# A change to a kernel

A Trainium2 kernel in raw Bass. Each change is traced through the code before it is run; then its result is given, and at the end why.

## The inputs

From the reference program:

~~~python
kernel_name = 'mk_seq_preln_d1_jaxref_r4_762ed8'
~~~

The reference program's inputs, by name, type and shape:

~~~text
L0_attn_x: float32 [8, 512, 256]
L0_attn_fWin: float32 [256, 1160]
L0_attn_fconvw: float32 [4, 1, 640]
L0_attn_fconvb: float32 [640]
L0_attn_fdtb: float32 [8]
L0_attn_fAlog: float32 [8]
L0_attn_fD: float32 [8]
L0_attn_fnormw: float32 [512]
L0_attn_fWout: float32 [512, 256]
L0_attn_bWin: float32 [256, 1160]
L0_attn_bconvw: float32 [4, 1, 640]
L0_attn_bconvb: float32 [640]
L0_attn_bdtb: float32 [8]
L0_attn_bAlog: float32 [8]
L0_attn_bD: float32 [8]
L0_attn_bnormw: float32 [512]
L0_attn_bWout: float32 [512, 256]
L0_attn_Wo: float32 [512, 256]
L0_attn_bo: float32 [256]
L0_ffn_W: float32 [256, 256]
L0_ffn_b: float32 [256]
L0_ffn_V_r: float32 [256, 32]
L0_ffn_C: float32 [256, 32]
~~~

## The kernel

This version passes the check below. Parts that the changes do not touch are left out, as marked.

~~~python
from contextlib import ExitStack
import concourse.bass as bass
from concourse import mybir
F32 = mybir.dt.float32
F32R = mybir.dt.float32r
ALU = mybir.AluOpType
ACT = mybir.ActivationFunctionType
P = 128
NB, T, D = 8, 512, 256
DI, NS, NH, HP = 512, 64, 8, 64
KW = 4
DPROJ = 2 * DI + 2 * NS + NH
Q = 128
NC = T // Q
KD = D // P
KI = DI // P
RANK = 32
EPS = 1e-5
A_FLOOR = -88.0
PIECES = 3
# ... lines 21 to 32 stand in the diff
LAST = ["1bt", "1x0", "1x1", "1x2", "1x3", "1s0", "1s1", "0ss", "0o0", "0o1", "1s2", "1o0", "1o1"]
assert len(LOOP) % 2 == 0
def misc_use(phase, it, name):
    if phase == "start":
        n = START.index(name)
# ... lines 38 to 43 left out
def build(nc, x, consts, selcol, win, convw, convb, dtb, alog, dskip, normw, woutT, wo, bo, ffT, ffb, vrT, cT, out):
    with ExitStack() as ctx:
        def sb(name, shape, dt=F32):
            return ctx.enter_context(nc.sbuf_tensor(name, shape, dt))
        def sem(name):
            return ctx.enter_context(nc.semaphore(name))
        cst = sb("cst", [P, 4, P])
# ... lines 51 to 53 left out
        w_hi = sb("w_hi", [P, 2, KD, DPROJ - NH], F32R)
        w_lo = sb("w_lo", [P, 2, KD, DPROJ - NH], F32R)
# ... lines 56 to 61 left out
        dsk = sb("dsk", [P, 2, KI])
        nw = sb("nw", [P, 2, KI])
        wc = sb("wc", [P, 2, KI, D])
        wff = sb("wff", [P, KD, D])
        bo_sb = sb("bo_sb", [P, D])
        ffb_sb = sb("ffb_sb", [P, D])
        xin = sb("xin", [P, NC, D])
        xres = sb("xres", [P, NC, D])
# ... lines 70 to 91 left out
        ot = sb("ot", [P, NC, D])
# ... lines 93 to 109 left out
        bs = sb("bs", [P, NH, T])
# ... lines 111 to 113 left out
        yg = sb("yg", [P, 2, KI, T])
        sq = sb("sq", [P, 2, T])
        sqsum = sb("sqsum", [P, T])
        flat = "p a t -> p (a t)"
        NW = DPROJ - NH
# ... lines 119 to 129 stand in the diff
        pj, py, mi = banks("pj", 3), banks("py", 2), banks("mi", 2)
        gm, = banks("gm", 1)
        tail_t, tail_f = [pj[1], pj[2], py[1], gm], [py[0], pj[0], mi[0], mi[1]]
        def ring(name, n=2):
            return [sem(f"{name}_full{i}") for i in range(n)], [sem(f"{name}_free{i}") for i in range(n)]
        pj_full, pj_free = ring("pj", 3)
        py_full, py_free = ring("py")
        mi_full, mi_free = ring("mi")
        (passed, i_loaded, c_loaded, v_loaded, f_loaded, setup_done, wdt_hi_ready, wdt_lo_ready, a_exp, x_loaded,
# ... lines 139 to 142 left out
         otb_ready, out_stored) = (sem(n) for n in (
            "passed i_loaded c_loaded v_loaded f_loaded setup_done wdt_hi_ready wdt_lo_ready a_exp x_loaded "
            "ln1_stats ln1_mv ln1_ve ln1_rstd xn_ready xnt_hi_ready xres_ready na_ready e_ready u_ready ln_ready "
            "r_ready al_ready s_ready wd_ready w_ready conv_first bc_ready "
            "xs_ready xw_ready m_ready c2_ready hs_ready yg_ready sq_step sqsum_ready ms_ready rms_ready "
            "ln2_stats ln2_mv ln2_ve ln2_rstd xn2_ready otb_ready out_stored").split())
        last_sq = sem("last_sq")
        du_ready, dd_ready, rq_ready, r1_ready, r2_ready = (sem(n) for n in "du_ready dd_ready rq_ready r1_ready r2_ready".split())
        dt_ready, adt_ready = [sem("dt_ready_f"), sem("dt_ready_b")], [sem("adt_ready_f"), sem("adt_ready_b")]
        res_step = sem("res_step")
        end_ready = sem("end_ready")
        rows_stored, decays_ready, decays_stored = sem("rows_stored"), sem("decays_ready"), sem("decays_stored")
        bs_loaded = [sem(f"bs_loaded{p}") for p in range(KI)]
        es_loaded = [sem(f"es_loaded{p}") for p in range(KI)]
        rows_dram = nc.dram_tensor("rows_dram", (2, 2, NH, T), F32, kind="Internal").ap()
        sq_added = sem("sq_added")
        decayed, bounded = sem("decayed"), sem("bounded")
        gm_full, gm_ready = sem("gm_full"), sem("gm_ready")
        conv_step = [None, sem("conv_step1"), sem("conv_step2")]
        end_mixed, end_sums, end_ms, end_rms, end_res, end_stats, end_mv, end_var, end_rstd, end_shift = (sem(n) for n in (
            "end_mixed end_sums end_ms end_rms end_res end_stats end_mv end_var end_rstd end_shift").split())
# ... lines 164 to 174 stand in the diff
            return n % 3, b * (2 * NT // 3) + n // 3
        def py_use(b, d, p):
            n = KI * d + p
            return n % 2, b * KI + n // 2
        def alone(eng):
            eng.sem_inc(passed, 1)
# ... lines 181 to 218 stand in the diff
                    sp.dma_start(dst, bcm[NS:P, d, :]).then_inc(cc_loaded[d], 16)
            def put_rows(phase, it, b, d):
                bank, used = misc_use(phase, it, f"{d}ST")
                sp.wait_ge(mi_free[bank], used + 2)
                alone(sp)
                for c in range(NC):
                    sp.dma_start(rows_dram[d, 0, :, Q * c:Q * c + Q], s_rows[NH * c:NH * c + NH, d, 0, :]).then_inc(rows_stored, 16)
            def put_decays(b, d):
                sp.wait_ge(decays_ready, 2 * b + d + 1)
                alone(sp)
                for c in range(NC):
                    sp.dma_start(rows_dram[d, 1, :, Q * c:Q * c + Q], s_rows[NH * c:NH * c + NH, d, 1, :]).then_inc(decays_stored, 16)
            def pair_done(b, d, p):
                if not (isinstance(b, int) and b == d == 0):
                    bank, used = py_use(b - 1 + d, 1 - d, p)
# ... lines 234 to 239 stand in the diff
                pair_done(b, d, p)
                sp.dma_start(bs[:, 2 * p:2 * p + 2, :], rows_dram[d, 0, 2 * p:2 * p + 2, :].partition_broadcast(P)).then_inc(bs_loaded[p], 16)
            def repeat_decays(b, d, p):
# ... lines 243 to 246 left out
                for e2 in range(2):
                    sp.dma_start(es[HP * e2:HP * e2 + HP, p, LATER[d]],
                                 rows_dram[d, 1, 2 * p + e2, LATER[d]].partition_broadcast(HP)).then_inc(es_loaded[p], 16)
            def store(phase, it, b, c):
                bank, used = misc_use(phase, it, f"f{c}")
                sp.wait_ge(mi_free[bank], used + 2)
                alone(sp)
                sp.dma_start(out[b, Q * c:Q * c + Q, :], ot[:, c, :]).then_inc(out_stored, 16)
            def load_x(phase, it, b):
                bank, used = misc_use(phase, it, "a1")
                sp.wait_ge(mi_full[bank], used + 1)
                alone(sp)
                sp.dma_start(xin[:], x[b].rearrange("(c p) d -> p c d", p=P)).then_inc(x_loaded, 16)
            def load_residual(b):
                sp.wait_ge(xn2_ready, NC * b)
# ... lines 262 to 293 stand in the diff
                put_rows("loop", it, it + 1, 0)
                copy_c(it + 1, 0)
                repeat_heads(it + 1, 0, 0)
                put_decays(it + 1, 0)
                repeat_heads(it + 1, 0, 1)
# ... lines 299 to 312 left out
                copy_c(it + 1, 1)
                repeat_heads(it + 1, 1, 1)
                repeat_decays(it + 1, 1, 0)
                repeat_decays(it + 1, 1, 1)
                repeat_heads(it + 1, 1, 2)
# ... lines 318 to 323 stand in the diff
            for c in range(NC):
                sp.wait_ge(end_out, c + 1)
                sp.dma_start(out[NB - 1, Q * c:Q * c + Q, :], ot[:, c, :]).then_inc(out_stored, 16)
            sp.wait_ge(out_stored, 16 * NC * NB + 1)
        @block.tensor
        def _(pe):
            def misc(phase, it, name):
                bank, used = misc_use(phase, it, name)
                pe.wait_ge(mi_free[bank], used + 1)
                return mi[bank], mi_full[bank]
            def fold(n):
                if n == 0:
                    pe.wait_ge(g_loaded, 16 * 6)
# ... lines 337 to 346 left out
            def norm_transposed(phase, it, b):
# ... lines 348 to 353 left out
            def released(phase, it, name):
                bank, used = misc_use(phase, it, name)
                pe.wait_ge(mi_free[bank], used + 2)
            def wait_xnt(phase, it):
                for k in range(KD):
                    released(phase, it, f"a{k}")
                alone(pe)
            def three_passes(ps, hi, lo):
                for k in range(KD):
                    pe.matmul(ps[:], hi(k), xnt_hi[:, k, :], start=(k == 0), stop=False)
                    pe.matmul(ps[:], hi(k), xnt_lo[:, k, :], start=False, stop=False)
                    mm = pe.matmul(ps[:], lo(k), xnt_hi[:, k, :], start=False, stop=(k == KD - 1))
# ... lines 366 to 378 stand in the diff
                    mm = pe.matmul(ps[:], wdt_both[:, k, :], xnt_lo[:, k, :], start=False, stop=(k == KD - 1))
                mm.then_inc(full, 1)
            def dt_transposed(phase, it):
                released(phase, it, "dtm")
# ... lines 383 to 388 left out
            def sums(phase, it, b, d):
# ... lines 390 to 394 left out
            def s_transposed(phase, it, b, d):
                released(phase, it, f"{d}S")
                ps, full = misc(phase, it, f"{d}ST")
                alone(pe)
                pe.transpose(ps[0:NCH, 0:Q], s_all[:, d, 0].rearrange("p c h -> p (c h)"), ident).then_inc(full, 1)
# ... lines 400 to 518 left out
            def reversed_scan(phase, it, b, nxt):
# ... lines 520 to 565 left out
                if more:
                    project(nxt, 0, 6)
                if not more:
                    last_sums(b, 0)
                if more:
# ... lines 571 to 595 stand in the diff
                state(phase, it, b, 0, 1)
                state(phase, it, b, 0, 2)
# ... lines 598 to 610 stand in the diff
                sums(phase, it, b, 1)
                intra(b, 0, 1)
                project(b, 1, 3)
                s_transposed(phase, it, b, 1)
# ... lines 615 to 627 stand in the diff
                    feed(phase, it, 0)
                    feed(phase, it, 1)
# ... lines 630 to 634 left out
                    feed(phase, it, 3)
                inter(phase, it, b, 0, 3)
# ... lines 637 to 659 stand in the diff
                forward_scan("loop", it, it + 1, it)
# ... lines 661 to 683 left out
        def _(act):
            def misc(phase, it, name):
# ... lines 686 to 695 stand in the diff
                nc.scalar.activation(wdt_both[:], wdt, ACT.Copy).then_inc(wdt_hi_ready, 1)
                act.wait_ge(v_loaded, 16 * 8)
                nc.scalar.activation(arow[:], arow[:], ACT.Exp).then_inc(a_exp, 1)
            def fold(n):
                d, t = divmod(n, KI)
                if n == 0:
                    act.wait_ge(f_loaded, 16 * 8)
                ps, free = misc("start", 0, f"w{n}")
                nc.scalar.activation(wc[:, d, t, :], ps[:, 0:D], ACT.Copy, scale=nw[:, d, t:t + 1]).then_inc(free, 1)
            def norm_high(phase, it, k):
                ps, _ = misc(phase, it, f"a{k}")
                nc.scalar.activation(xnt_hi[:, k, :], ps[:], ACT.Copy).then_inc(xnt_hi_ready, 1)
            def dt_bias(phase, it):
                if phase == "loop":
                    act.wait_ge(out_stored, 16 * NC * it + 1)
                ps, free = misc(phase, it, "dtm")
                nc.scalar.activation(dt_t, ps[0:4 * NH, :], ACT.Identity, bias=dtb_sb[:, 0:1]).then_inc(free, 1)
            def soft_exp(b):
                act.wait_ge(na_ready, b + 1)
                nc.scalar.activation(e[:], na[:], ACT.Exp).then_inc(e_ready, 1)
            def soft_log(b):
                act.wait_ge(u_ready, b + 1)
                nc.scalar.activation(lnu[:], u1[:], ACT.Ln).then_inc(ln_ready, 1)
            def row_copy(phase, it, d):
                ps, free = misc(phase, it, f"{d}ST")
                nc.scalar.activation(s_rows[:, d, 0, :], ps[0:NCH, 0:Q], ACT.Copy).then_inc(free, 1)
            def row_decays(phase, it, d):
                bank, used = misc_use(phase, it, f"{d}ST")
                act.wait_ge(mi_free[bank], used + 2)
                nc.scalar.activation(s_rows[:, d, 1, :], s_rows[:, d, 0, :], ACT.Exp).then_inc(decays_ready, 1)
            def conv_start(b, d, t):
# ... lines 727 to 733 left out
            def conv_end(b, d, t):
# ... lines 735 to 740 left out
            def gate(b, d, t):
                bank, used = pj_use(b, d, t)
                act.wait_ge(pj_full[bank], used + 1)
                nc.scalar.activation(sz[:, d, t - NCONV, :], pj[bank][:], ACT.Silu).then_inc(pj_free[bank], 1)
# ... lines 745 to 759 left out
            def decay(b, d, h):
                act.wait_ge(bounded, NH * (2 * b + d) + h + 1)
                nc.scalar.activation(bs[:, h, :], bs[:, h, :], ACT.Exp, scale=-1.0).then_inc(decayed, 1)
            def square(phase, it, b, d, t):
                u = 2 * b + d
                act.wait_ge(yg_ready, KI * u + t + 1)
                if t == 0 and phase == "loop":
                    bank, used = misc_use(phase, it, f"{1 - d}ss")
                    act.wait_ge(mi_full[bank], used + 1)
# ... lines 769 to 773 left out
                nc.scalar.activation(to, yg[:, d, t, :], ACT.Square).then_inc(sq_step, 1)
# ... lines 775 to 778 left out
            def norm1_scale(b, c):
                act.wait_ge(ln1_shift, b + 1)
                nc.scalar.activation(xin[:, c, :], xin[:, c, :], ACT.Identity, bias=shift1[:, c:c + 1],
                                     scale=rstd1[:, c:c + 1]).then_inc(xn_ready, 1)
# ... lines 783 to 789 left out
            def last_square(b, t):
                act.wait_ge(yg_ready, KI * (2 * b + 1) + t + 1)
                nc.scalar.activation(last_squares[:, t, :], yg[:, 1, t, :], ACT.Square).then_inc(last_sq, 1)
# ... lines 793 to 796 left out
            def last_copy(c):
# ... lines 798 to 800 left out
                nc.scalar.activation(xn2t[:, c % 2], tail_t[c][:, 0:D].rearrange("p (k n) -> p k n", k=KD),
                                     ACT.Copy).then_inc(end_copied, 1)
            def conv_ends(b, d, *tiles):
                for t in tiles:
                    conv_end(b, d, t)
            def gates(b, d, *tiles):
                for t in tiles:
                    gate(b, d, t)
            def reversed_scan(phase, it, b, nxt):
# ... lines 810 to 858 left out
                if more:
# ... lines 860 to 867 left out
                    gate(nxt, 0, 7)
# ... lines 869 to 871 left out
                    square(phase, it, b, 1, 3)
# ... lines 873 to 898 stand in the diff
                bound(b, 0, 3)
# ... lines 900 to 912 stand in the diff
                conv_start(b, 1, 3)
                row_copy(phase, it, 1)
# ... lines 915 to 921 left out
                row_decays(phase, it, 1)
# ... lines 923 to 931 stand in the diff
                    norm1_scale(b + 1, 0)
                    norm1_scale(b + 1, 1)
                conv_start(b, 1, 4)
                conv_end(b, 1, 1)
# ... lines 936 to 939 left out
                conv_end(b, 1, 2)
                conv_end(b, 1, 3)
                gate(b, 1, 5)
                gate(b, 1, 6)
# ... lines 944 to 968 stand in the diff
                forward_scan("loop", it, it + 1)
# ... lines 970 to 978 left out
        def _(dve):
            for s in (*pj_free, *py_free, *mi_free):
                dve.sem_inc(s, 1)
            for s in (m_ready, c2_ready):
                dve.sem_inc(s, 2)
            dve.sem_inc(out_stored, 1)
            def misc(phase, it, name):
                bank, used = misc_use(phase, it, name)
                dve.wait_ge(mi_full[bank], used + 1)
                return mi[bank], mi_free[bank]
            def setup():
                dve.memset(wdt[:, :, 2 * NH:P], 0.0)
                dve.memset(dtb_sb[:], 0.0)
                dve.memset(halves[:], -0.5).then_inc(setup_done, 1)
# ... lines 993 to 1003 stand in the diff
                                  ALU.subtract).then_inc(wdt_lo_ready, 1)
                dve.wait_ge(a_exp, 1)
                dve.tensor_scalar(abc[:], arow[:].unsqueeze(1).broadcast_to([P, NC, 2 * NH]), -1.0, None,
                                  ALU.mult)
            def fold_ffn():
# ... lines 1009 to 1015 stand in the diff
                alone(dve)
                dve.bn_aggr(mv1[:, c, :], st1[:, c, :]).then_inc(ln1_mv, 1)
            def norm_low(phase, it, b, k):
                ps, free = misc(phase, it, f"a{k}")
                dve.wait_ge(xnt_hi_ready, KD * b + k + 1)
                dve.tensor_tensor(xnt_lo[:, k, :], ps[:], xnt_hi[:, k, :].bitcast(F32), ALU.subtract).then_inc(free, 1)
            def soft_in(phase, it):
                ps, free = misc(phase, it, "dtt")
                parts = ps[:, 0:4 * NCH].rearrange("p (c l n) -> p c n l", c=NC, l=2)
                dve.tensor_reduce(v[:], parts, mybir.AxisListType.X, ALU.add).then_inc(free, 1)
            def soft_abs(phase, it):
                bank, used = misc_use(phase, it, "dtt")
                dve.wait_ge(mi_free[bank], used + 2)
                dve.scalar_tensor_tensor(na[:], v[:], -1.0, v[:], ALU.mult, ALU.min).then_inc(na_ready, 1)
            def soft_one(b):
                dve.wait_ge(e_ready, b + 1)
                dve.tensor_scalar(u1[:], e[:], 1.0, None, ALU.add).then_inc(u_ready, 1)
            def soft_du(b):
                dve.wait_ge(u_ready, b + 1)
                dve.tensor_scalar(du[:], u1[:], -1.0, None, ALU.add).then_inc(du_ready, 1)
            def soft_dd(b):
                dve.wait_ge(du_ready, b + 1)
                dve.scalar_tensor_tensor(dd[:], du[:], 0.0, du[:], ALU.is_equal, ALU.add).then_inc(dd_ready, 1)
            def soft_rq(b):
                dve.wait_ge(dd_ready, b + 1)
                dve.reciprocal(rq[:], dd[:]).then_inc(rq_ready, 1)
            def soft_ratio(b):
                dve.wait_ge(ln_ready, b + 1)
                dve.wait_ge(rq_ready, b + 1)
                dve.tensor_tensor(r1[:], lnu[:], rq[:], ALU.mult).then_inc(r1_ready, 1)
            def soft_fill(b):
                dve.wait_ge(r1_ready, b + 1)
                dve.scalar_tensor_tensor(r2[:], du[:], 0.0, r1[:], ALU.is_equal, ALU.add).then_inc(r2_ready, 1)
            def soft_log1p(b):
                dve.wait_ge(r2_ready, b + 1)
                dve.tensor_tensor(r3[:], r2[:], e[:], ALU.mult).then_inc(r_ready, 1)
            def dt_value(b, d):
                cols = slice(NH * d, NH * d + NH)
                dve.wait_ge(r_ready, b + 1)
                dve.scalar_tensor_tensor(dt[:, d], v[:, :, cols], 0.0, r3[:, :, cols], ALU.max, ALU.add).then_inc(dt_ready[d], 1)
            def dt_decay(b, d):
                cols = slice(NH * d, NH * d + NH)
                dve.wait_ge(dt_ready[d], b + 1)
                dve.tensor_tensor(adt[:, d], dt[:, d], abc[:, :, cols], ALU.mult).then_inc(adt_ready[d], 1)
            def dt_floor(b, d):
                dve.wait_ge(adt_ready[d], b + 1)
                dve.tensor_scalar(al[:, d], adt[:, d], A_FLOOR, None, ALU.max).then_inc(al_ready, 1)
            def s_copy(phase, it, d):
                ps, free = misc(phase, it, f"{d}S")
                dve.tensor_copy(s_all[:, d].rearrange("p s c h -> p (s c h)"), ps[:, 0:2 * NCH]).then_inc(free, 1)
            def s_copied(phase, it, d):
                bank, used = misc_use(phase, it, f"{d}S")
                dve.wait_ge(mi_free[bank], used + 2)
            def s_neg(phase, it, d):
                s_copied(phase, it, d)
                dve.tensor_scalar(neg_s[:, d], s_all[:, d, 0].rearrange("p c h -> p (c h)"), -1.0, None,
                                  ALU.mult).then_inc(s_ready, 1)
            def s_rest(phase, it, d):
                s_copied(phase, it, d)
                s, end = (s_all[:, d, i].rearrange("p c h -> p (c h)") for i in range(2))
                dve.tensor_tensor(wd[:, d], end, s, ALU.subtract).then_inc(wd_ready, 1)
            def conv(b, d, t, s):
# ... lines 1078 to 1081 left out
                if s == 1:
                    dve.wait_ge(conv_first, NCONV * u + t + 1)
                else:
                    dve.wait_ge(conv_step[s - 1], NCONV * u + t + 1)
# ... lines 1086 to 1088 left out
            def convs(b, d, t):
                for s in range(1, KW):
                    conv(b, d, t, s)
            def x_tokens(phase, it, d, j):
                ps, free = misc(phase, it, f"{d}x{j}")
                c = ORDER[d][j]
                dve.tensor_tensor(xdt[:, c, :].rearrange("p (h q) -> p h q", h=NH), ps[:].rearrange("p (h q) -> p h q", h=NH),
                                  dt[:, d, c, :].unsqueeze(2).broadcast_to([P, NH, HP]), ALU.mult).then_inc(free, 1)
# ... lines 1097 to 1125 left out
            def gate(b, d, p):
                bank, used = py_use(b, d, p)
                dve.wait_ge(py_free[bank], used + 2)
                dve.tensor_tensor(yg[:, d, p, :], yg[:, d, p, :], sz[:, d, p, :], ALU.mult).then_inc(yg_ready, 1)
# ... lines 1130 to 1187 left out
            def reversed_scan(phase, it, b, nxt):
# ... lines 1189 to 1260 left out
                if more:
                    conv(nxt, 0, 4, 3)
                outputs(b, 1, 3)
                if not more:
                    gate(b, 1, 3)
            def forward_scan(phase, it, b, last):
# ... lines 1267 to 1274 stand in the diff
                dt_decay(b, 1)
                if ahead:
                    norm1_bn(b + 1, 0)
# ... lines 1278 to 1336 left out
                conv(b, 1, 2, 2)
                weights(phase, it, b, 0, 7)
                conv(b, 1, 3, 1)
                conv(b, 1, 3, 2)
# ... lines 1341 to 1349 stand in the diff
                if more:
                    feed(phase, it, last, 2)
                conv(b, 1, 4, 1)
                if more:
                    feed(phase, it, last, 3)
                conv(b, 1, 4, 2)
                conv(b, 1, 4, 3)
# ... lines 1357 to 1392 stand in the diff
                reversed_scan("loop", it, it, it + 1)
# ... lines 1394 to 1409 left out
        def _(pool):
            def keep_x(b):
                pool.wait_ge(r_loaded, 16 * (b + 1))
                pool.tensor_tensor(xres[:], xres[:], bo_sb[:].unsqueeze(1).broadcast_to([P, NC, D]), ALU.add).then_inc(xres_ready, 1)
# ... lines 1414 to 1443 left out
            def mean_square(phase, it, d):
                bank, used = misc_use(phase, it, f"{d}ss")
                pool.wait_ge(mi_free[bank], used + 2)
# ... lines 1447 to 1449 left out
            def decayed_x(phase, it, b, d, j):
# ... lines 1451 to 1453 left out
                pool.wait_ge(mi_free[bank], used + 2)
# ... lines 1455 to 1457 left out
                pool.tensor_tensor(xw[:, j, :].rearrange(hq, h=NH), xdt[:, c, :].rearrange(hq, h=NH),
                                   w_end[:, d, o:o + NH].unsqueeze(2).broadcast_to([P, NH, HP]), ALU.mult).then_inc(xw_ready, 1)
# ... lines 1460 to 1462 left out
            def decayed_state(phase, it, b, d, j):
# ... lines 1464 to 1466 left out
                pool.wait_ge(mi_free[bank], used + 2)
                o = ORDER[d][j] * NH
                pool.tensor_tensor(hs[:].rearrange("p r (e q) -> p (r e) q", e=2),
                                   hst[:, j - 1].rearrange("p r (e q) -> p (r e) q", e=2),
                                   e_end[:, d, o:o + NH].unsqueeze(2).broadcast_to([P, NH, HP]), ALU.mult).then_inc(hs_ready, 1)
            def gate(b, d, p):
                bank, used = py_use(b, d, p)
                pool.wait_ge(py_free[bank], used + 2)
                pool.tensor_tensor(yg[:, d, p, :], yg[:, d, p, :], sz[:, d, p, :], ALU.mult).then_inc(yg_ready, 1)
# ... lines 1476 to 1579 left out
def _arrays(inputs):
# ... lines 1581 to 1584 left out
    consts = np.zeros((P, 4, P), np.float32)
# ... lines 1586 to 1621 left out
~~~

## The check

Each version is built for the chip and then run in the instruction-level simulator with its race detector on. The run must end, and the outputs must be finite and agree with the reference within bounds. A version can fail by a data race, a semaphore race, a deadlock, NaN or inf, wrong values, a read of memory that it has not written, or a refusal by the build. The simulator fills memory that was never written with NaN and refuses most reads of bytes that still belong to an earlier tile.

## Change 1, to the kernel above

~~~diff
--- before.py
+++ after.py
@@ -21,12 +21,12 @@
 COLS = [2 * DI] + [DI + P * t for t in range(KI)] + [P * t for t in range(KI)]
 NCONV = 1 + KI
 NT = len(COLS)
+WIN = [slice(DI, 2 * DI + 2 * NS), slice(0, DI)]
 ORDER = [list(range(NC)), list(reversed(range(NC)))]
 LATER = [slice(Q, T), slice(0, T - Q)]
 FFN = ["t0", "t1", "f0", "f1", "t2", "t3", "f2", "f3"]
-START = (["a0", "a1", "dtm", "dtt", "0S", "0ST"]
-         + ["w0", "w1", "0bt", "0x0", "w2", "0x1", "0x2", "0x3", "w3", "0s0", "w4", "0s1", "0s2", "w5", "w6",
-     "1S", "1ST", "w7", "w8"])
+START = (["a0", "a1", "dtm", "dtt", "w0", "w1", "0S", "0ST", "w2", "w3", "w4", "w5", "w6", "w7", "w8"]
+         + ["0bt", "0x0", "0x1", "0x2", "0x3", "0s0", "0s1", "0s2", "1S", "1ST"])
 LOOP = ["1bt", "1x0", "1x1", "1x2", "1x3", "a0", "a1", "1s0", "1s1", "dtm", "dtt", "0ss", "0o0", "0o1",
         "1s2", "0S", "0ST", "0bt", "0x0", "0x1", "0x2", "0x3", "0s0", "1ss", "0s1", "0s2", "1o0", "1o1",
         "1S", "1ST", "t0", "t1", "f0", "f1", "t2", "t3", "f2", "f3"]
@@ -119,11 +119,11 @@
         raw_w = [[yg[:, 0].rearrange(flat)[:, 0:NW], yg[:, 1].rearrange(flat)[:, 0:NW]],
                  [xs[:, 1].rearrange(flat)[:, 0:NW], sz[:, 1].rearrange(flat)[:, 0:NW]]]
         wdt = hs[:, 0:KD, :]
-        raw_woutT = yg[:, 1]
-        raw_wo = xres[:]
-        raw_ffT = ot[:, 2:4, :]
+        raw_woutT = bs[:, 0:KI, :]
+        raw_wo = bs[:, KI:KI + 2, :].rearrange("p a (b n) -> p (a b) n", b=2)
+        raw_ffT = bs[:, KI + 2, :].rearrange("p (k n) -> p k n", k=KD)
         LOW = slice(HP, HP + RANK)
-        raw_vrT, raw_cT = ot[LOW, 0, :], ot[LOW, 1, :]
+        raw_vrT, raw_cT = bs[LOW, KI + 3, 0:D], bs[LOW, KI + 3, D:2 * D]
         last_squares = xs[:, 0]
         def banks(name, n):
             return [ctx.enter_context(nc.psum_tensor(f"{name}{i}", [P, T], F32)) for i in range(n)]
@@ -164,11 +164,12 @@
         end_turned, end_copied, end_fed, end_bias, end_out, end_added = (sem(n) for n in (
             "end_turned end_copied end_fed end_bias end_out end_added").split())
         g_loaded = sem("g_loaded")
+        x_first = [sem(f"x_first{c}") for c in range(NC)]
         r_loaded = sem("r_loaded")
         ln1_shift, ln2_shift = sem("ln1_shift"), sem("ln2_shift")
-        w_loaded = [sem("w_loaded_f"), sem("w_loaded_b")]
-        w_hi_ready = [sem("w_hi_ready_f"), sem("w_hi_ready_b")]
-        w_lo_ready = [sem("w_lo_ready_f"), sem("w_lo_ready_b")]
+        w_loaded = [[sem(f"w_loaded_{s}{g}") for g in range(2)] for s in "fb"]
+        w_hi_ready = [[sem(f"w_hi_ready_{s}{g}") for g in range(2)] for s in "fb"]
+        w_lo_ready = [[sem(f"w_lo_ready_{s}{g}") for g in range(2)] for s in "fb"]
         cc_loaded = [sem("cc_loaded_f"), sem("cc_loaded_b")]
         def pj_use(b, d, t):
             n = NT * d + t
@@ -181,38 +182,44 @@
         block = ctx.enter_context(nc.Block())
         @block.sync
         def _(sp):
-            def load_win(d):
-                for k in range(KD):
-                    sp.dma_start(raw_w[d][k], win[d][P * k:P * k + P, 0:NW]).then_inc(w_loaded[d], 16)
-            sp.dma_start(xin[:], x[0].rearrange("(c p) d -> p c d", p=P)).then_inc(x_loaded, 16)
-            sp.dma_start(cst[:], consts).then_inc(i_loaded, 16)
-            load_win(0)
-            for d in range(2):
-                sp.dma_start(wdt[:, :, NH * d:NH * d + NH],
-                             win[d][:, NW:DPROJ].rearrange("(k p) n -> p k n", p=P)).then_inc(c_loaded, 16)
-            for d in range(2):
+            def load_first(c):
+                sp.dma_start(xin[:, c, :], x[0, Q * c:Q * c + Q, :]).then_inc(x_first[c], 16)
+            def load_consts():
+                sp.dma_start(cst[:], consts).then_inc(i_loaded, 16)
+            def load_win(d, g, k):
+                sp.dma_start(raw_w[d][k][:, WIN[g]], win[d][P * k:P * k + P, WIN[g]]).then_inc(w_loaded[d][g], 16)
+            def load_dt():
+                sp.wait_ge(setup_done, 1)
+                for d in range(2):
+                    sp.dma_start(wdt[:, :, NH * d:NH * d + NH],
+                                 win[d][:, NW:DPROJ].rearrange("(k p) n -> p k n", p=P)).then_inc(c_loaded, 16)
+            def load_small(d):
+                if d == 0:
+                    sp.wait_ge(setup_done, 1)
                 sp.dma_start(cw[:, d], convw[d]).then_inc(v_loaded, 16)
                 sp.dma_start(cb[:, d], convb[d]).then_inc(v_loaded, 16)
-                if d == 0:
-                    sp.wait_ge(setup_done, 1)
                 sp.dma_start(dtb_sb[NH * d:NH * d + NH, :], dtb[d].rearrange("(h o) -> h o", o=1)).then_inc(v_loaded, 16)
                 sp.dma_start(arow[:, NH * d:NH * d + NH], alog[d].partition_broadcast(P)).then_inc(v_loaded, 16)
-            load_win(1)
-            for d in range(2):
-                sp.dma_start(nw[:, d], normw[d]).then_inc(f_loaded, 16)
-                for e2 in range(2):
-                    sp.dma_start(dsk[HP * e2:HP * e2 + HP, d, :],
-                                 dskip[d][e2].partition_broadcast(HP)).then_inc(f_loaded, 16)
-            sp.dma_start(bo_sb[:], bo.partition_broadcast(P)).then_inc(f_loaded, 16)
-            sp.dma_start(ffb_sb[:], ffb.partition_broadcast(P)).then_inc(f_loaded, 16)
-            sp.dma_start(raw_wo, wo.rearrange("(m p) n -> p m n", p=P)).then_inc(g_loaded, 16)
-            sp.dma_start(raw_ffT, ffT.rearrange("(k p) n -> p k n", p=P)).then_inc(g_loaded, 16)
-            sp.dma_start(raw_vrT, vrT).then_inc(g_loaded, 16)
-            sp.dma_start(raw_cT, cT).then_inc(g_loaded, 16)
-            sp.wait_ge(w_lo_ready[0], KD)
-            for d in range(2):
-                sp.dma_start(raw_woutT[:, 2 * d:2 * d + 2, :],
-                             woutT[d].rearrange("(m p) n -> p m n", p=P)).then_inc(g_loaded, 16)
+            def load_rest():
+                for d in range(2):
+                    sp.dma_start(nw[:, d], normw[d]).then_inc(f_loaded, 16)
+                    for e2 in range(2):
+                        sp.dma_start(dsk[HP * e2:HP * e2 + HP, d, :],
+                                     dskip[d][e2].partition_broadcast(HP)).then_inc(f_loaded, 16)
+                sp.dma_start(bo_sb[:], bo.partition_broadcast(P)).then_inc(f_loaded, 16)
+                sp.dma_start(ffb_sb[:], ffb.partition_broadcast(P)).then_inc(f_loaded, 16)
+            def load_fold(d):
+                if d == 0:
+                    sp.dma_start(raw_wo, wo.rearrange("(m p) n -> p m n", p=P)).then_inc(g_loaded, 16)
+                if d < 2:
+                    sp.dma_start(raw_woutT[:, 2 * d:2 * d + 2, :],
+                                 woutT[d].rearrange("(m p) n -> p m n", p=P)).then_inc(g_loaded, 16)
+                else:
+                    sp.dma_start(raw_ffT, ffT.rearrange("(k p) n -> p k n", p=P)).then_inc(g_loaded, 16)
+                    sp.dma_start(raw_vrT, vrT).then_inc(g_loaded, 16)
+                    sp.dma_start(raw_cT, cT).then_inc(g_loaded, 16)
+            def load_residual0():
+                sp.dma_start(xres[:], x[0].rearrange("(c p) d -> p c d", p=P)).then_inc(r_loaded, 16)
             def copy_c(b, d):
                 sp.wait_ge(bc_ready, 2 * b + d + 1)
                 for dst in (cc[0:NS, d, :], cc[NS:P, d, :], cz[0:NS, :]):
@@ -234,6 +241,12 @@
                     sp.wait_ge(py_full[bank], used + 1)
                     alone(sp)
             def repeat_heads(b, d, p):
+                if isinstance(b, int) and b == d == p == 0:
+                    for n in range(2 * KI + 1):
+                        bank, used = misc_use("start", 0, f"w{n}")
+                        sp.wait_ge(mi_full[bank], used + 1)
+                    bank, used = misc_use("start", 0, f"w{2 * KI}")
+                    sp.wait_ge(mi_free[bank], used + 2)
                 if p == 0:
                     sp.wait_ge(rows_stored, 16 * NC * (2 * b + d + 1))
                     alone(sp)
@@ -262,32 +275,51 @@
                 sp.wait_ge(otb_ready, b)
                 alone(sp)
                 sp.dma_start(xres[:], x[b].rearrange("(c p) d -> p c d", p=P)).then_inc(r_loaded, 16)
-            load_x("start", 0, 1)
-            copy_c(0, 0)
-            put_rows("start", 0, 0, 0)
-            repeat_heads(0, 0, 0)
-            put_decays(0, 0)
-            repeat_decays(0, 0, 0)
-            repeat_heads(0, 0, 1)
-            repeat_decays(0, 0, 1)
-            repeat_heads(0, 0, 2)
-            repeat_decays(0, 0, 2)
-            repeat_heads(0, 0, 3)
-            repeat_decays(0, 0, 3)
-            bank, used = misc_use("start", 0, f"w{2 * KI - 1}")
-            sp.wait_ge(mi_full[bank], used + 1)
-            sp.dma_start(xres[:], x[0].rearrange("(c p) d -> p c d", p=P)).then_inc(r_loaded, 16)
-            copy_c(0, 1)
-            put_rows("start", 0, 0, 1)
-            repeat_heads(0, 1, 0)
-            put_decays(0, 1)
-            repeat_decays(0, 1, 0)
-            repeat_heads(0, 1, 1)
-            repeat_decays(0, 1, 1)
-            repeat_heads(0, 1, 2)
-            repeat_decays(0, 1, 2)
-            repeat_heads(0, 1, 3)
-            repeat_decays(0, 1, 3)
+            def opening():
+                load_first(0)
+                load_first(1)
+                load_first(2)
+                load_first(3)
+                load_consts()
+                load_win(0, 0, 0)
+                load_win(0, 0, 1)
+                load_dt()
+                load_small(0)
+                load_small(1)
+                load_win(0, 1, 0)
+                load_win(0, 1, 1)
+                load_rest()
+                load_fold(0)
+                load_fold(1)
+                load_fold(2)
+                load_win(1, 0, 0)
+                load_win(1, 0, 1)
+                load_win(1, 1, 0)
+                load_win(1, 1, 1)
+                load_residual0()
+                load_x("start", 0, 1)
+                copy_c(0, 0)
+                put_rows("start", 0, 0, 0)
+                repeat_heads(0, 0, 0)
+                put_decays(0, 0)
+                repeat_decays(0, 0, 0)
+                repeat_heads(0, 0, 1)
+                repeat_decays(0, 0, 1)
+                repeat_heads(0, 0, 2)
+                repeat_decays(0, 0, 2)
+                repeat_heads(0, 0, 3)
+                repeat_decays(0, 0, 3)
+                copy_c(0, 1)
+                put_rows("start", 0, 0, 1)
+                repeat_heads(0, 1, 0)
+                put_decays(0, 1)
+                repeat_decays(0, 1, 0)
+                repeat_heads(0, 1, 1)
+                repeat_decays(0, 1, 1)
+                repeat_heads(0, 1, 2)
+                repeat_decays(0, 1, 2)
+                repeat_heads(0, 1, 3)
+                repeat_decays(0, 1, 3)
             def turn(it, more):
                 if more:
                     load_x("loop", it, it + 2)
@@ -318,6 +350,7 @@
                 repeat_heads(it + 1, 1, 3)
                 repeat_decays(it + 1, 1, 2)
                 repeat_decays(it + 1, 1, 3)
+            opening()
             with sp.Fori(0, NB - 2) as it:
                 turn(it, True)
             turn(NB - 2, False)
@@ -366,13 +399,15 @@
                 return mm
             def project(b, d, t):
                 bank, used = pj_use(b, d, t)
-                if isinstance(b, int) and b == t == 0 and d == 1:
-                    pe.wait_ge(w_lo_ready[1], KD)
+                if isinstance(b, int) and b == 0 and t in (0, NCONV):
+                    pe.wait_ge(w_lo_ready[d][t // NCONV], KD)
                 pe.wait_ge(pj_free[bank], used + 1)
                 c0 = COLS[t]
                 three_passes(pj[bank], lambda k: w_hi[:, d, k, c0:c0 + P],
                              lambda k: w_lo[:, d, k, c0:c0 + P]).then_inc(pj_full[bank], 1)
             def dt_project(phase, it):
+                if phase == "start":
+                    pe.wait_ge(wdt_lo_ready, 1)
                 ps, full = misc(phase, it, "dtm")
                 for k in range(KD):
                     pe.matmul(ps[:], wdt_both[:, k, :], xnt_hi[:, k, :], start=(k == 0), stop=False)
@@ -571,25 +606,16 @@
                     project(nxt, 0, 7)
             def forward_scan(phase, it, b, last):
                 more = phase == "loop"
-                if not more:
-                    fold(0)
-                    fold(1)
                 project(b, 0, NT - 1)
                 b_tokens(phase, it, b, 0)
                 x_tokens(phase, it, b, 0, 0)
-                if not more:
-                    fold(2)
                 scores(phase, it, b, 0)
                 x_tokens(phase, it, b, 0, 1)
                 x_tokens(phase, it, b, 0, 2)
                 project(b, 1, 0)
                 x_tokens(phase, it, b, 0, 3)
-                if not more:
-                    fold(3)
                 state(phase, it, b, 0, 0)
                 project(b, 1, 1)
-                if not more:
-                    fold(4)
                 project(b, 1, 2)
                 if more:
                     squares(phase, it, last, 1)
@@ -598,13 +624,8 @@
                 intra(b, 0, 0)
                 if more:
                     mix(phase, it, last, 1, 0)
-                if not more:
-                    fold(5)
-                if more:
                     mix(phase, it, last, 1, 1)
                     mix(phase, it, last, 1, 2)
-                if not more:
-                    fold(6)
                 inter(phase, it, b, 0, 0)
                 if more:
                     mix(phase, it, last, 1, 3)
@@ -615,13 +636,8 @@
                 inter(phase, it, b, 0, 1)
                 project(b, 1, 4)
                 intra(b, 0, 2)
-                if not more:
-                    fold(7)
                 if more:
                     norm2_transposed(phase, it, last, 0)
-                if not more:
-                    fold(8)
-                if more:
                     norm2_transposed(phase, it, last, 1)
                 inter(phase, it, b, 0, 2)
                 if more:
@@ -637,23 +653,32 @@
                 project(b, 1, 5)
                 project(b, 1, 6)
                 project(b, 1, 7)
+            def opening():
+                norm_transposed("start", 0, 0)
+                wait_xnt("start", 0)
+                project(0, 0, 0)
+                dt_project("start", 0)
+                project(0, 0, 1)
+                dt_transposed("start", 0)
+                project(0, 0, 2)
+                project(0, 0, 3)
+                project(0, 0, 4)
+                project(0, 0, 5)
+                fold(0)
+                fold(1)
+                sums("start", 0, 0, 0)
+                s_transposed("start", 0, 0, 0)
+                fold(2)
+                project(0, 0, 6)
+                fold(3)
+                project(0, 0, 7)
+                fold(4)
+                fold(5)
+                fold(6)
+                fold(7)
+                fold(8)
             pe.wait_ge(i_loaded, 16)
-            norm_transposed("start", 0, 0)
-            wait_xnt("start", 0)
-            pe.wait_ge(w_lo_ready[0], KD)
-            project(0, 0, 0)
-            pe.wait_ge(wdt_lo_ready, 1)
-            dt_project("start", 0)
-            project(0, 0, 1)
-            dt_transposed("start", 0)
-            project(0, 0, 2)
-            project(0, 0, 3)
-            project(0, 0, 4)
-            project(0, 0, 5)
-            sums("start", 0, 0, 0)
-            project(0, 0, 6)
-            s_transposed("start", 0, 0, 0)
-            project(0, 0, 7)
+            opening()
             forward_scan("start", 0, 0, None)
             with pe.Fori(0, NB - 2) as it:
                 reversed_scan("loop", it, it, it + 1)
@@ -686,10 +711,9 @@
                 bank, used = misc_use(phase, it, name)
                 act.wait_ge(mi_full[bank], used + 1)
                 return mi[bank], mi_free[bank]
-            def split_high(d):
-                act.wait_ge(w_loaded[d], 16 * KD)
-                for k in range(KD):
-                    nc.scalar.activation(w_hi[:, d, k, :], raw_w[d][k], ACT.Copy).then_inc(w_hi_ready[d], 1)
+            def split_high(d, g, k):
+                act.wait_ge(w_loaded[d][g], 16 * KD)
+                nc.scalar.activation(w_hi[:, d, k, WIN[g]], raw_w[d][k][:, WIN[g]], ACT.Copy).then_inc(w_hi_ready[d][g], 1)
             def split_dt_high():
                 act.wait_ge(c_loaded, 16 * 2)
                 act.wait_ge(setup_done, 1)
@@ -873,26 +897,16 @@
             def forward_scan(phase, it, b):
                 more = phase == "loop"
                 ahead = not (isinstance(b, int) and b == NB - 1)
-                if not more:
-                    fold(0)
-                    split_high(1)
-                    fold(1)
                 b_tokens(phase, it, 0)
-                if not more:
-                    fold(2)
                 gate(b, 0, NT - 1)
                 decay_w(b, 0)
                 bound(b, 0, 0)
                 bound(b, 0, 1)
-                if not more:
-                    fold(3)
                 decay(b, 0, 0)
                 decay_e(b, 0)
                 conv_start(b, 1, 0)
                 decay(b, 0, 1)
                 conv_start(b, 1, 1)
-                if not more:
-                    fold(4)
                 bound(b, 0, 2)
                 decay(b, 0, 2)
                 conv_start(b, 1, 2)
@@ -900,13 +914,9 @@
                 decay(b, 0, 3)
                 bound(b, 0, 4)
                 bound(b, 0, 5)
-                if not more:
-                    fold(5)
                 decay(b, 0, 4)
                 decay(b, 0, 5)
                 bound(b, 0, 6)
-                if not more:
-                    fold(6)
                 decay(b, 0, 6)
                 bound(b, 0, 7)
                 square(phase, it, b, 0, 0)
@@ -923,9 +933,6 @@
                 conv_end(b, 1, 0)
                 if more:
                     norm2_scale(b - 1, 3)
-                if not more:
-                    fold(7)
-                if more:
                     norm2(phase, it, 2)
                     norm2(phase, it, 3)
                 if ahead:
@@ -944,25 +951,49 @@
                 conv_end(b, 1, 4)
                 gate(b, 1, 7)
                 square(phase, it, b, 0, 2)
-            for c in range(NC):
-                norm1_scale(0, c)
-            split_high(0)
-            for k in range(KD):
-                norm_high("start", 0, k)
-            split_dt_high()
-            conv_start(0, 0, 0)
-            dt_bias("start", 0)
-            conv_start(0, 0, 1)
-            soft_exp(0)
-            conv_start(0, 0, 2)
-            soft_log(0)
-            conv_start(0, 0, 3)
-            conv_start(0, 0, 4)
-            row_copy("start", 0, 0)
-            row_decays("start", 0, 0)
-            conv_ends(0, 0, 0, 1, 2)
-            conv_ends(0, 0, 3, 4)
-            gates(0, 0, 5, 6, 7)
+            def opening():
+                split_high(0, 0, 0)
+                split_high(0, 0, 1)
+                norm1_scale(0, 0)
+                norm1_scale(0, 1)
+                norm1_scale(0, 2)
+                norm1_scale(0, 3)
+                norm_high("start", 0, 0)
+                norm_high("start", 0, 1)
+                split_dt_high()
+                split_high(0, 1, 0)
+                split_high(0, 1, 1)
+                conv_start(0, 0, 0)
+                dt_bias("start", 0)
+                conv_start(0, 0, 1)
+                soft_exp(0)
+                conv_start(0, 0, 2)
+                soft_log(0)
+                conv_start(0, 0, 3)
+                conv_start(0, 0, 4)
+                split_high(1, 0, 0)
+                split_high(1, 0, 1)
+                split_high(1, 1, 0)
+                split_high(1, 1, 1)
+                fold(0)
+                fold(1)
+                row_copy("start", 0, 0)
+                row_decays("start", 0, 0)
+                fold(2)
+                fold(3)
+                conv_end(0, 0, 0)
+                conv_end(0, 0, 1)
+                conv_end(0, 0, 2)
+                conv_end(0, 0, 3)
+                conv_end(0, 0, 4)
+                gate(0, 0, 5)
+                gate(0, 0, 6)
+                gate(0, 0, 7)
+                fold(4)
+                fold(5)
+                fold(6)
+                fold(7)
+            opening()
             forward_scan("start", 0, 0)
             with act.Fori(0, NB - 2) as it:
                 reversed_scan("loop", it, it, it + 1)
@@ -993,11 +1024,10 @@
             def zeros():
                 dve.memset(cz[NS:P, :], 0.0)
                 dve.memset(hst[:], 0.0).then_inc(setup_done, 1)
-            def split_low(d):
-                for k in range(KD):
-                    dve.wait_ge(w_hi_ready[d], k + 1)
-                    dve.tensor_tensor(w_lo[:, d, k, :], raw_w[d][k], w_hi[:, d, k, :].bitcast(F32),
-                                      ALU.subtract).then_inc(w_lo_ready[d], 1)
+            def split_low(d, g, k):
+                dve.wait_ge(w_hi_ready[d][g], k + 1)
+                dve.tensor_tensor(w_lo[:, d, k, WIN[g]], raw_w[d][k][:, WIN[g]], w_hi[:, d, k, WIN[g]].bitcast(F32),
+                                  ALU.subtract).then_inc(w_lo_ready[d][g], 1)
             def split_dt_low():
                 dve.wait_ge(wdt_hi_ready, 1)
                 dve.tensor_tensor(wdt_both[:, :, 2 * NH:4 * NH], wdt[:, :, 0:2 * NH], wdt_both[:, :, 0:2 * NH].bitcast(F32),
@@ -1009,7 +1039,10 @@
                 ps, free = misc("start", 0, f"w{2 * KI}")
                 dve.tensor_tensor(wff[:], ps[:].rearrange("p (k n) -> p k n", k=KD), raw_ffT, ALU.add).then_inc(free, 1)
             def norm1_bn(b, c):
-                dve.wait_ge(x_loaded, 16 * (b + 1))
+                if isinstance(b, int) and b == 0:
+                    dve.wait_ge(x_first[c], 16)
+                else:
+                    dve.wait_ge(x_loaded, 16 * b)
                 dve.bn_stats(st1[:, c, :], xin[:, c, :]).then_inc(ln1_stats, 1)
             def norm1_aggr(b, c):
                 dve.wait_ge(ln1_stats, NC * b + c + 1)
@@ -1267,8 +1300,6 @@
                 more = phase == "loop"
                 ahead = not (isinstance(b, int) and b == NB - 1)
                 dt_value(b, 1)
-                if not more:
-                    split_low(1)
                 x_tokens(phase, it, 0, 0)
                 scores(b, 0)
                 x_tokens(phase, it, 0, 1)
@@ -1341,9 +1372,6 @@
                 conv(b, 1, 2, 3)
                 if more:
                     feed(phase, it, last, 0)
-                if not more:
-                    fold_ffn()
-                if more:
                     feed(phase, it, last, 1)
                 outputs(b, 0, 2)
                 conv(b, 1, 3, 3)
@@ -1357,36 +1385,60 @@
                 s_neg(phase, it, 1)
                 s_rest(phase, it, 1)
                 outputs(b, 0, 3)
+            def opening():
+                zeros()
+                norm1_bn(0, 0)
+                norm1_bn(0, 1)
+                norm1_bn(0, 2)
+                norm1_bn(0, 3)
+                norm1_aggr(0, 0)
+                norm1_aggr(0, 1)
+                norm1_aggr(0, 2)
+                norm1_aggr(0, 3)
+                split_low(0, 0, 0)
+                split_low(0, 0, 1)
+                norm_low("start", 0, 0, 0)
+                norm_low("start", 0, 0, 1)
+                split_dt_low()
+                split_low(0, 1, 0)
+                split_low(0, 1, 1)
+                conv(0, 0, 0, 1)
+                conv(0, 0, 0, 2)
+                conv(0, 0, 0, 3)
+                conv(0, 0, 1, 1)
+                conv(0, 0, 1, 2)
+                conv(0, 0, 1, 3)
+                soft_in("start", 0)
+                soft_abs("start", 0)
+                soft_one(0)
+                soft_du(0)
+                soft_dd(0)
+                soft_rq(0)
+                conv(0, 0, 2, 1)
+                conv(0, 0, 2, 2)
+                conv(0, 0, 2, 3)
+                soft_ratio(0)
+                soft_fill(0)
+                soft_log1p(0)
+                dt_value(0, 0)
+                dt_decay(0, 0)
+                dt_floor(0, 0)
+                conv(0, 0, 3, 1)
+                conv(0, 0, 3, 2)
+                conv(0, 0, 3, 3)
+                s_copy("start", 0, 0)
+                s_neg("start", 0, 0)
+                s_rest("start", 0, 0)
+                conv(0, 0, 4, 1)
+                conv(0, 0, 4, 2)
+                conv(0, 0, 4, 3)
+                split_low(1, 0, 0)
+                split_low(1, 0, 1)
+                split_low(1, 1, 0)
+                split_low(1, 1, 1)
+                fold_ffn()
             setup()
-            zeros()
-            for c in range(NC):
-                norm1_bn(0, c)
-            for c in range(NC):
-                norm1_aggr(0, c)
-            split_low(0)
-            for k in range(KD):
-                norm_low("start", 0, 0, k)
-            split_dt_low()
-            convs(0, 0, 0)
-            convs(0, 0, 1)
-            soft_in("start", 0)
-            soft_abs("start", 0)
-            soft_one(0)
-            soft_du(0)
-            soft_dd(0)
-            soft_rq(0)
-            convs(0, 0, 2)
-            soft_ratio(0)
-            soft_fill(0)
-            soft_log1p(0)
-            dt_value(0, 0)
-            dt_decay(0, 0)
-            dt_floor(0, 0)
-            convs(0, 0, 3)
-            convs(0, 0, 4)
-            s_copy("start", 0, 0)
-            s_neg("start", 0, 0)
-            s_rest("start", 0, 0)
+            opening()
             dve.wait_ge(f_loaded, 16 * 8)
             forward_scan("start", 0, 0, None)
             with dve.Fori(0, NB - 2) as it:
~~~

### Trace

1. Hunks in order.
- `WIN` = columns 512:1152 (g=0) and 0:512 (g=1). `START` is reordered, still 25 names.
- `raw_woutT`, `raw_wo`, `raw_ffT`, `raw_vrT`, `raw_cT` move from `yg[:, 1]`, `xres`, `ot` into `bs` rows 0:4, 4:6, 6, 7.
- New semaphores `x_first[0..3]`; `w_loaded`, `w_hi_ready`, `w_lo_ready` become [d][g].
- SP loads become functions. `load_dt` waits `setup_done`. The line `sp.wait_ge(w_lo_ready[0], KD)` is removed.
- `repeat_heads(0, 0, 0)` waits `mi_full` of w0..w8 and `mi_free` of w8.
- SP `opening()`; the `xres` load loses its wait on w7.
- PE `project` waits `w_lo_ready[d][t // NCONV]` at t = 0 and 5; `dt_project` takes the `wdt_lo_ready` wait.
- PE folds leave `forward_scan` for `opening()`.
- ACT `split_high(d, g, k)`; folds and `split_high(1)` move to `opening()`.
- DVE `split_low(d, g, k)`; `norm1_bn` waits `x_first[c]` or `x_loaded` ≥ 16·b; `split_low(1)` and `fold_ffn` move to `opening()`.

2. Shapes. DPROJ = 1024+128+8 = 1160, NW = 1152, and the two `WIN` slices cover 0:1152 once. COLS = [1024, 512, 640, 768, 896, 0, 128, 256, 384], NCONV = 5. Tiles 0..4 read 512:1152 (g=0) and tiles 5..8 read 0:512 (g=1), as `t // NCONV` gives. `bs` is [128, 8, 512]: `raw_woutT` is [128, 4, 512], `raw_wo` [128, 4, 256], `raw_ffT` [128, 2, 256], row 7 halves [32, 256]. These equal the old shapes and do not overlap. About ten semaphores are added to roughly a hundred, against the 256 on the core that the Trainium skill gives in "Trainium Kernel Development and Optimization", of which some are reserved.

3. Split waits. `w_loaded[d][g]` gets two DMAs and each `split_high` waits the full 32. `split_low` waits k+1 on a semaphore raised only by ACT. `project(0, d, 0)` and `project(0, d, 5)` wait 2; later tiles follow on PE. `project(0, 1, 5)` is called with the int 0, so the g=1 wait of direction 1 is emitted.

4. `x_loaded`. Batch 0 no longer counts, so `load_x("start", 0, 1)` gives 16 and `norm1_bn(1)` waits 16·1. Loop trip 0 loads batch 2, total 32, wait 32. Trip 5 loads batch 7, total 112, wait 16·7 = 112. The counts agree.

5. Ring `mi`. Indices: a0 0, a1 1, dtm 2, dtt 3, w0 4, w1 5, 0S 6, 0ST 7, w2 8, w3 9, w4 10 … w8 14, 0bt 15, 0x0..0x3 16..19, 0s0..0s2 20..22, 1S 23, 1ST 24. PE issues the names in this order. The rest of `misc_use` is left out; with two banks, use n needs the release of n−2. 0S needs ACT `fold(0)`, 0ST needs `fold(1)` and DVE `s_copy`, w2 needs `s_copy`, w3 needs `row_copy`.

6. Is there a cycle before w4? ACT `fold(0)` follows `conv_start(0, 0, 4)` and `split_high(1, …)`. These need PE project 4 and SP loads that wait only on `setup_done`. PE `project(0, 0, 5)` needs `split_low(0, 1, 1)`, early on DVE, and bank 2 from tile 2. DVE `s_copy` follows conv of tile 3, which needs only `conv_start(0, 0, 3)`. None of these closes a loop.

7. Ring `pj`, bank t % 3. Project 6 needs the release of tile 3 and project 7 that of tile 4. The releasing line is left out. In the passing order PE ran projects 6 and 7 around `s_transposed`: project 6 came before it, while ACT ran `row_copy` before every `conv_end`. So tile 3 is released without `conv_end`, that is at `conv_start` or a DVE `conv`. New order: project 7 follows `fold(3)`, DVE conv of tile 4 follows `s_rest`, which needs only 0S. ACT `gate(0, 0, 7)` needs project 7 and precedes ACT `fold(4)`; PE issues project 7 before `fold(4)`. PE `fold(4)` needs ACT `fold(2)`, which precedes the gates. PE `fold(6)` needs ACT `fold(4)`, `fold(8)` needs ACT `fold(6)`, 0bt needs `fold(7)`, 0x0 needs `fold_ffn`, which ends DVE `opening()`. All can be met.

8. SP. `copy_c(0, 0)` waits `bc_ready`, from `conv_end(0, 0, 0)` by its place, then `put_rows`, then the fold waits. No fold depends on a later SP instruction. Waits on w0..w7 `mi_full` come after the values have been reached; each semaphore has PE as its only incrementer, and the value names one matmul.

9. `bs` reuse. `repeat_heads(0, 0, 0)` writes rows 0:2 after all nine PE folds and after `fold_ffn` read row 6. Later p follow on SP after the same waits. ACT `bound` and `decay` touch `bs` in `forward_scan`, behind the head loads. Closed by the new waits.

10. `raw_w[0][1]` in `yg[:, 1]`: the old DMA of `woutT` over it is gone, so dropping `w_lo_ready[0]` on SP costs nothing. `xres` no longer holds `wo`; its load is the first write, and `keep_x` reads `bo_sb` later than before relative to nothing changed in its waits. Does `keep_x(0)` depend on `f_loaded`? It waits `r_loaded` only. In the old code SP waited `mi_full` of w7 before the load. PE `fold(7)` needed the release of earlier folds by ACT, whose `fold(0)` holds `act.wait_ge(f_loaded, 16 * 8)`. That chain ordered the `bo_sb` DMA before the residual load, hence before `keep_x(0)`.

11. New code: `load_residual0()` is issued after `load_rest()` with no wait between. Before it SP waits only on `setup_done`. The Trainium skill, "DMA: Bandwidth & Descriptors", states that completion is not first-in first-out per issuing engine and that only the completion semaphore orders. So `r_loaded` ≥ 16 may not imply `f_loaded` = 128; it would if the later DMA uses every SDMA engine that the earlier ones use, which is not worked out here. `keep_x` reads `bo_sb[:]` after `pool.wait_ge(r_loaded, 16 * (b + 1))` alone. The pool program order, lines 1476 to 1579, is left out; a wait on `f_loaded` there, or an earlier pool step behind DVE's `forward_scan`, would close this. DVE has such a wait printed after its opening; none is printed for pool.

12. `raw_w[1]` in `xs[:, 1]` and `sz[:, 1]`. ACT reads them in `split_high(1, …)`, DVE in `split_low(1, …)`. Direction 1 `conv_end` and `gate` follow `project(0, 1, 0)`, which waits only g=0 of `w_lo_ready[1]`. `conv_end(0, 1, t)` needs DVE convs in `forward_scan`, after all four splits. `gate(0, 1, 5)` follows the g=1 wait. Closed. For `yg[:, 0]`, written by DVE outputs in `forward_scan`, the splits come earlier on DVE, and PE waits for `w_lo_ready[0]` of both groups before it raises the `py_full` that the outputs wait for.

13. `wdt`. `load_dt` writes columns 0:16, the memset 16:128; both precede `split_dt_high` by `c_loaded` and `setup_done`. `setup_done` ≥ 1 is met first by `setup()` in DVE order, and the dtb load kept this wait.

14. `last_squares`, `hs` aliasing `wdt`, and `ot` are only relieved: `dt_t` and the removed `ot` aliases lose readers. `abc` is written in `split_dt_low` without an increment, with many waited DVE steps before `dt_decay`.

15. Weighing. No deadlock, shape fault or count mismatch follows from steps 2 to 9. The one open access is Pool's read of `bo_sb` in `keep_x(0)`. The removed wait on w7 was the printed chain to `f_loaded`, and no printed wait replaces it. The pool lines left out could hold a wait, so this is not certain. The forecast is a data race between the `bo_sb` DMA and `keep_x(0)`.

Verdict before the run: it fails with a data race (chance of passing: 50 in 100).

### Result

The version passed the check.

## Why change 1 passed

A near version failed with a data race:

~~~text
RaceCondition: Single-core race (core 0)
WRITE(bs) without proper synchronization with prior op READ(bs) which is DVE instruction #56, but this WRITE is only synchronized with DVE instructions through #51. The current op is SDMA packets on HWDGE queue of SP (qSPDynamicHW) engines 0,1,2,3,4,5,6,7,8,9,10,11,12,13,14,15 (#59 on engine 0).
Prior Instruction I-3126 : DVE TensorTensor wait:S[mi_full0]>=8 out=[dt.float32@wff_set:[[512, 128], [1, 512]]] in=[dt.float32@mi0_set:[[512, 128], [1, 512]], dt.float32@bs_set+3072:[[4096, 128], [1, 512]]] op=AluOpType.add  update:S[mi_free0]++1
[cut]
~~~

From that version to this one:

~~~diff
--- before.py
+++ after.py
@@ -148,5 +148,4 @@
             "ln2_stats ln2_mv ln2_ve ln2_rstd xn2_ready otb_ready out_stored").split())
         last_sq = sem("last_sq")
-        wff_ready = sem("wff_ready")
         du_ready, dd_ready, rq_ready, r1_ready, r2_ready = (sem(n) for n in "du_ready dd_ready rq_ready r1_ready r2_ready".split())
         dt_ready, adt_ready = [sem("dt_ready_f"), sem("dt_ready_b")], [sem("adt_ready_f"), sem("adt_ready_b")]
@@ -247,5 +246,6 @@
                         bank, used = misc_use("start", 0, f"w{n}")
                         sp.wait_ge(mi_full[bank], used + 1)
-                    sp.wait_ge(wff_ready, 1)
+                    bank, used = misc_use("start", 0, f"w{2 * KI}")
+                    sp.wait_ge(mi_free[bank], used + 2)
                 if p == 0:
                     sp.wait_ge(rows_stored, 16 * NC * (2 * b + d + 1))
@@ -1039,5 +1039,4 @@
                 ps, free = misc("start", 0, f"w{2 * KI}")
                 dve.tensor_tensor(wff[:], ps[:].rearrange("p (k n) -> p k n", k=KD), raw_ffT, ALU.add).then_inc(free, 1)
-                dve.sem_inc(wff_ready, 1)
             def norm1_bn(b, c):
                 if isinstance(b, int) and b == 0:
~~~

The riskiest place is the reuse of `bs`. `raw_ffT` is row 6, read by DVE in `fold_ffn`, and `repeat_heads` later overwrites `bs[:, 2 * p:2 * p + 2, :]`.

The message's `bs_set+3072` is 6·512, row 6. w8 has index 14 in `START`: bank 0, `used` = 7, which matches `wait:S[mi_full0]>=8` on I-3126. The racing write is likely `repeat_heads(0, 0, 3)`, rows 6:8; the message does not name p.

The near version signalled with a separate `dve.sem_inc(wff_ready, 1)` after the `tensor_tensor`. The message shows the write ordered only through DVE #51, while the read is #56.

The deciding rule comes from the Trainium skill, "PSUM — Partial Sum Buffer": semaphore operations run on the sequencer, which waits only for dispatch of earlier instructions. An increment attached to the engine instruction signals completion; a standalone one behind it, with no wait or drain between, does not. Message and page agree.

The passing version has `sp.wait_ge(mi_free[bank], used + 2)`, which is 9: the initial 1 plus eight releases of bank 0. The last is the `.then_inc(free, 1)` on that read. All later `repeat_heads` DMAs are issued behind this wait. The earlier kernel kept `raw_ffT` in `ot`, so this pair did not exist. The simulator reported no race on `bo_sb`; the chip was not run.

The trace in hindsight. Step 9 closed the `bs` risk correctly. Step 15 went wrong: step 11's "none is printed for pool" became the forecast, although the pool program was left out and step 11 had itself named an earlier pool step behind DVE's `forward_scan` as a way out. Step 15 weighed the case as if only `r_loaded` preceded `keep_x(0)`.

The printed code argued otherwise. The pool program is unchanged, and the old `xres` load waited for w7, which PE issued after `state(phase, it, b, 0, 0)`. That step likely needs `xw_ready` from pool's `decayed_x`, so a `keep_x(0)` placed before it would have deadlocked the old kernel. `decayed_x` reads `xdt`, written in DVE's `forward_scan` behind `dve.wait_ge(f_loaded, 16 * 8)`. That chain likely orders the `bo_sb` load; this is inferred, not run on its own.

Step 8's "come after the values have been reached" is unsupported. `copy_c(0, 0)` and `put_rows` precede it, but w4..w8 may still be pending (the loop covers w0..w8, not w0..w7 as step 8 says), so those waits can block. This is harmless, since no fold needs SP afterwards. Step 14's first sentence is unsupported too: the diff leaves the aliases `last_squares` and `wdt` as they were, and no printed line takes a reader from `dt_t`.

To carry over. When a change stages data in a buffer that a DMA later overwrites, check that the DMA waits, directly or through a chain of waits, for an increment by `.then_inc` on the last reading instruction or a later compute instruction of that engine, not for a separate `sem_inc` with no wait or drain before it. When a removed wait seems to free a reader whose engine program is unchanged, first work out where the old waits force that reader to stand.
